# A change to a kernel

A Trainium2 kernel in raw Bass. Each change is traced through the code before it is run; then its result is given, and at the end why.

## The inputs

From the reference program:

~~~python
kernel_name = 'mk_gnn_resnorm_d2_gnn_r32_2d070c'
~~~

The reference program's inputs, by name, type and shape:

~~~text
x: float32 [3125, 64]
src: int32 [53125]
dst: int32 [53125]
edge_attr_3: float32 [53125, 3]
edge_attr_64: float32 [53125, 64]
L0_gnn_W: float32 [8, 64, 64]
L0_gnn_root: float32 [64, 64]
L0_gnn_gamma: float32 [64]
L0_gnn_beta: float32 [64]
L1_gnn_W1: float32 [64, 128]
L1_gnn_b1: float32 [128]
L1_gnn_W2: float32 [128, 64]
L1_gnn_b2: float32 [64]
L1_gnn_bn_gamma: float32 [64]
L1_gnn_bn_beta: float32 [64]
~~~

## The kernel

This version passes the check below. Parts that the changes do not touch are left out, as marked.

~~~python
import math
from contextlib import ExitStack
import concourse.bass as bass
from concourse import mybir
F32 = mybir.dt.float32
I32 = mybir.dt.int32
I16 = mybir.dt.int16
U8 = mybir.dt.uint8
F8 = mybir.dt.float8e4
BF16 = mybir.dt.bfloat16
ALU = mybir.AluOpType
ACT = mybir.ActivationFunctionType
AX = mybir.AxisListType
def gnn_two_layers(nc, x, src, dst, ea3, ea64, wk_d, root_d, gamma0, beta0,
                   w1_d, b1_d, w2_d, b2_d, gamma1, beta1, out):
    P = 128
    N, C = x.shape
# ... lines 18 to 21 left out
    SLOTS = 4
    CH = 8
    T = -(-E // (P * CH * SLOTS)) * CH * SLOTS
    NCH = T // CH
    AHEAD = 2 * SLOTS
    STEP = 2
# ... lines 28 to 31 left out
    ZW = KIN * WIN
# ... lines 33 to 35 left out
    PN = 125
    EVEN = PN // 16 * 16
    NT = N // PN
# ... lines 39 to 49 left out
    GROUP = 2
# ... lines 51 to 53 left out
    GPC = CH // GROUP
    NA = -(-(N + GWIN) // 4) * 4
    MB = 2
    MANY = 3
    KEPT = 4
    FEW_FROM = NCH - 2 * SLOTS
    TURN = MANY * SLOTS
    PAIRS_TURN = MANY
    TPA = 4
    AB = TPA * PN
    NAB = -(-N // AB)
    SPLIT = 3
    OVER_AT = 3
    WARM = 12
    TPP = 2 * TPA
    TAKEN = CH - 1
    TAKE_FROM, TAKE_TO = SLOTS - 1, NCH - 2 * SLOTS + 1
    TAKES = TAKE_TO - TAKE_FROM
    LEAD = 3
    assert (TAKE_TO - 1 - STEP) // STEP + 1 == (NCH - AHEAD) // STEP
    PARTS = 3
    HOTS = NT * P
    SHARP = 16384.0
    SHARES = {t: range(NT * (t - 1) // 6, NT * t // 6) for t in range(1, 7)}
    PIECES = (range(0, 7), range(7, 13), range(13, 19), range(19, NT))
    HIGH_BITS = -0x0F0F0F10
    COUNT_SCALE = 512.0
    NOWHERE = -8192.0
    MAGIC = 12582912.0
    EPS = 1e-5
    assert N == PN * NT and NB <= 4 and BLK == 4 and D == 3 and NK == 8 and NAB == 7 and NB * TPP >= NT > (NB - 1) * TPP
    assert NCH // STEP == NT + 1 and GPC == 4 and GPC % MANY == 1 and (FEW_FROM - 1 + GPC - 1) % MANY == 1 and FEW_FROM % STEP == 0
    assert all(N - (T - (FINAL - 2 * (NB - 1 - b)) * CH) * (WIN - 1) >= b * TPB * PN for b in range(1, NB))
    assert N - (T - FINAL * CH) * (WIN - 1) >= NE and 0 < NT - EARLY <= TPB
    assert NCH % SLOTS == 0 and TAKE_TO <= NCH - SLOTS and TAKE_TO * CH * P <= E
    assert 0 <= LASTROWS < TB and P == 2 * C and HID == P and FULL == T - 1 and GPC % MB == 0
    ctx = ExitStack()
    with ctx:
        def sb(name, shape, dt=F32):
            return ctx.enter_context(nc.sbuf_tensor(name, shape, dt))
        def sem(name):
            return ctx.enter_context(nc.semaphore(name))
        adj = sb("adj", [P, NT, NA], U8)
        src_col = sb("src_col", [P, T], I32)
        idx = sb("idx", [P, AHEAD * CH], I32)
        dst_col = sb("dst_col", [P, T])
# ... lines 100 to 123 left out
        whot = sb("whot", [P, 2, CH, ZW])
# ... lines 125 to 129 left out
        xs = sb("xs", [P, NT, PARTS * C], BF16)
        late = xs[:, :, :].rearrange("p t c -> p (t c)").bitcast(F32)
# ... lines 132 to 149 left out
        hots = [u[0:PN, N - (2 - b) * (HOTS // 4):N - (1 - b) * (HOTS // 4)].bitcast(F8) for b in range(2)]
        made = z_sb[0:TAKES, :, :, :, :].rearrange("p b t k w -> p (b t k w)")
        src_taken = made[:, HOTS // 4:HOTS // 4 + P].bitcast(I32)
        made = made[:, 0:HOTS // 4].bitcast(U8)
        above = whot[0:TAKES, :, :, :].rearrange("p s t w -> p (s t w)")[:, 0:HOTS // 2].bitcast(I16)
# ... lines 155 to 180 left out
        sq = whot[0:PN, :, :, :].rearrange("p s t w -> p (s t w)")[:, 0:NT * C].rearrange("p (t c) -> p t c", c=C)
# ... lines 182 to 191 left out
        unused = sb("unused", [PN, 1])
        fold = sb("fold", [P, C])
        cnt_rows = sb("cnt_rows", [TPB, PN])
        ln_sum = sb("ln_sum", [PN, NT])
        ln_sq_sum = sb("ln_sq_sum", [PN, NT])
        ln_std = sb("ln_std", [PN, NT])
        ln_rstd = sb("ln_rstd", [PN, NT])
        over = h.rearrange("p t c -> p (t c)").bitcast(I32)[:, 0:NA // 4]
        over_f = sq.rearrange("p t c -> p (t c)")[:, 0:NA // 4]
        over_row = sb("over_row", [PN, 1])
        fb_idx = sb("fb_idx", [P, 1], I32)
        fb_rel = sb("fb_rel", [P, 2])
        fb_hot = sb("fb_hot", [P, RW])
        fb_whot = rows[:, 1, :, :].rearrange("p t c -> p (t c)")[:, 0:CH * ZW].rearrange(
            "p (t k w) -> p t k w", k=KIN, w=WIN)
        table = basis[0:PN, :, :].rearrange("p t k -> p (t k)").bitcast(BF16)[:, 0:NT * SPLIT * C].rearrange(
            "p (t c) -> p t c", c=SPLIT * C)
        h_c = basis[:, :, :].rearrange("p t k -> p (t k)")[:, 0:NB * AB].rearrange("p (q n) -> p q n", q=NB)
        x1_dram = nc.dram_tensor("x1_scratch", (N, C), F32).ap()
# ... lines 211 to 217 stand in the diff
        missed_ps = ps[0:1, 3, 2 * RW + C:2 * RW + C + 1]
        xt_ps, xroot_ps = ps[0:C, 2, 2 * RW:2 * RW + PN], ps[0:PN, 3, 2 * RW:2 * RW + C]
        pads_set = sem("pads_set")
        src_loaded, dst_loaded, ea3_loaded = sem("src_loaded"), sem("dst_loaded"), sem("ea3_loaded")
        x_loaded, weights_loaded = sem("x_loaded"), sem("weights_loaded")
        late_loaded = sem("late_loaded")
        src_taken_loaded, codes_stored = sem("src_taken_loaded"), sem("codes_stored")
# ... lines 225 to 231 stand in the diff
        ends_f_ready = sem("ends_f_ready")
        SRC, DST = 1, 2
        turned = sem("turned")
        ends_ready, basis_in = sem("ends_ready"), sem("basis_in")
        SRC_COL, BASE_F, BASE, DST_COL = 1, 2, 3, 4
        rel_ready, beyond_ready = sem("rel_ready"), sem("beyond_ready")
        base_spread, missed_ready, missed_summed, flag_ready = (
            sem("base_spread"), sem("missed_ready"), sem("missed_summed"), sem("flag_ready"))
        over_ready, over_summed, over_flag_ready = sem("over_ready"), sem("over_summed"), sem("over_flag_ready")
        xt_turned, xt_ready, xroot_done, xroot_ready = (
            sem("xt_turned"), sem("xt_ready"), sem("xroot_done"), sem("xroot_ready"))
        idx_ready, idx_loaded = sem("idx_ready"), sem("idx_loaded")
        begun = sem("begun")
        gathered = [[sem(f"gathered{s}{half}") for half in "ab"] for s in range(SLOTS)]
# ... lines 246 to 252 stand in the diff
        agg_done, adj_kept = sem("agg_done"), sem("adj_kept")
        fb_ea, fb_z, fb_zsb, fb_done = sem("fb_ea"), sem("fb_z"), sem("fb_zsb"), sem("fb_done")
        fb_fetched = [sem("fb0_fetched"), sem("fb1_fetched")]
        fb_idx_ready = [sem("fb0_idx_ready"), sem("fb1_idx_ready")]
        fb_w, fb_t = [sem("fb0_w"), sem("fb1_w")], [sem("fb0_t"), sem("fb1_t")]
        fb_step, fb_added = [sem("fb0_step"), sem("fb1_step")], [sem("fb0_added"), sem("fb1_added")]
        counts_loaded, early_folded, early_step, early_summed = (
            [sem(f"{n}{e}") for e in range(2)] for n in (
                "counts_loaded", "early_folded", "early_step", "early_summed"))
        mean_ready, early_centred, early_squared, early_sq_summed = (
            [sem(f"{n}{e}") for e in range(2)] for n in (
                "mean_ready", "early_centred", "early_squared", "early_sq_summed"))
        squares_begun = sem("squares_begun")
        fold_ready, counted, folded = sem("fold_ready"), sem("counted"), sem("folded")
        var_known = sem("var_known")
        h_ready = sem("h_ready")
        h_summed = sem("h_summed")
        sq_summed = sem("sq_summed")
# ... lines 271 to 299 left out
        def bank_of(phase, g):
            return g % MB if phase is None else (phase + g) % MANY
# ... lines 302 to 339 left out
        def _(sp):
# ... lines 341 to 362 left out
                                 ).then_inc(cols_loaded, 16)
            def load_ea(c, s):
                sp.wait_ge(z_done, c * 2 + 2)
                sp.dma_start(rows[:, s, :, C:P], ea64_full[:, bass.ds(c * CH, CH), :]).then_inc(ea_loaded[s], 16)
            def load_x(n):
                sp.wait_ge(xt_turned, n)
                sp.sem_inc(begun, 1)
                sp.dma_start(x_now[:, :], x[bass.ds(n * PN, PN), :]).then_inc(x_copied, 16)
            def load_codes(c, par):
                sp.dma_start(codes[par], codes_dram[bass.ds(c - TAKE_FROM, 1), :].to_broadcast([P, HOTS])
                             ).then_inc(codes_loaded[par], 16)
            for s in range(SLOTS):
                load_ea(s, s)
            sp.wait_ge(codes_stored, 16)
            load_codes(TAKE_FROM, TAKE_FROM % 2)
            def load_chunk(i, s, taken_too=True):
                c = i * SLOTS + s
                load_ea(c, s)
# ... lines 381 to 387 stand in the diff
                for s in range(SLOTS):
                    load_chunk(i, s)
            for c in range(TAKE_TO // SLOTS * SLOTS, NCH - SLOTS):
                load_chunk(c // SLOTS, c % SLOTS, taken_too=(c < TAKE_TO))
            def load_counts(e, b):
                ts = bank_tiles(0, b)
                if b >= 2:
                    sp.wait_ge(early_folded[e], b - 1)
                sp.dma_start(cnt_rows[:, :], agg[0:1, 1, ts[0] * PN:(ts[-1] + 1) * PN].rearrange(
                    "o (t p) -> o t p", p=PN)).then_inc(counts_loaded[e], 16)
            sp.wait_ge(added, reached(1) * CH + 2 * CH)
            load_counts(0, 1)
            for s in range(SLOTS - 1):
                load_chunk(NCH // SLOTS - 1, s, taken_too=False)
# ... lines 402 to 408 stand in the diff
            for low in (0, C):
                sp.dma_start(w1[low:low + C, :], w1_d).then_inc(late_loaded, 16)
            sp.dma_start(w2[:, :], w2_d).then_inc(late_loaded, 16)
            for n, v in enumerate((gamma0, beta0)):
                sp.dma_start(vecs[:, n, :], v.rearrange("(a c) -> a c", a=1).to_broadcast([PN, C])
                             ).then_inc(late_loaded, 16)
            sp.wait_ge(z_done, NCH * 2)
            sp.dma_start(rows[0:REST, SLOTS - 1, CH - 1, C:P], ea64[FULL * P:E, :]).then_inc(ea_rest_loaded, 16)
            sp.wait_ge(ea_rest_loaded, 16)
            sp.dma_start(rows[:, SLOTS - 1, 0:CH - 1, C:P], ea64_full[:, FULL - CH + 1:FULL, :]).then_inc(
                ea_loaded[SLOTS - 1], 16)
            sp.wait_ge(added, reached(3) * CH + 2 * CH)
            load_counts(0, 3)
            sp.wait_ge(flag_ready, 1)
            flag = sp.value_load(missed_any[0:1, 0:1], min_val=0, max_val=1 << 30)
            with sp.If(flag > 0):
                sp.wait_ge(agg_done, 1)
                with sp.Fori(0, FULL) as t:
# ... lines 427 to 441 left out
        def _(pool):
# ... lines 443 to 448 left out
            def gather_chunk(r, n, in_step=True, last=False, one_taken=True):
                c, s = r * AHEAD + n, n % SLOTS
                if isinstance(r, int) and r == 0 and n < STEP:
# ... lines 452 to 455 left out
                for t in range(TAKEN if one_taken else CH):
                    if in_step and t % GROUP == 0:
                        pool.wait_ge(m_ready, c * GPC + (t // GROUP + 1 - LEAD * GPC))
# ... lines 459 to 465 left out
            for c in range(SLOTS):
                gather_chunk(0, c, in_step=False, one_taken=(c >= TAKE_FROM))
# ... lines 468 to 491 left out
        def _(pe):
# ... lines 493 to 511 left out
            def turn_x():
                nc.tensor.transpose(xt_ps, x_now[:, :], ident[0:PN, 0:PN]).then_inc(xt_turned, 1)
            def through_root(j):
                pe.wait_ge(xt_ready, j + 1)
                nc.tensor.matmul(xroot_ps, xt[:, :], root[:, :], start=True, stop=True).then_inc(xroot_done, 1)
            ALL = slice(0, CH)
            def count_pairs(c, g, n, par, phase):
                t = g * GROUP + n
                if n == 0:
                    if t % (CH // 2) == 0:
                        pe.wait_ge(oh_ready, c * 2 + (t // (CH // 2) + 1))
                    pe.wait_ge(adj_kept, c * GPC + (g + 1 + KEPT - (MB if phase is None else MANY)))
                return nc.tensor.matmul(m_ps[0:PN, bank_of(phase, g), 0:PAIRS], ohp[:, par, t, :], pair[:, par, t, :],
                                        start=(n == 0), stop=(n == GROUP - 1), skip_group_check=True)
            def carry_over(c, g, par, bank):
                t = g * GROUP + GROUP - 1
                at = pe.value_load(bass.AP(turn, offset=c * GPC + g, ap=[[G, 1], [1, 1]]))
                nc.tensor.matmul(
                    m_ps[0:PN, bank, 0:PAIRS].rearrange("p (j w) -> p j w", w=GWIN)[:, :, 0],
                    ohp[:, par, t, :],
                    bass.AP(pair, offset=at + (par * CH + t) * PAIRS, ap=[[2 * CH * PAIRS, P], [GWIN, NT]]),
                    start=False, stop=True, skip_group_check=True).then_inc(m_ready, 1)
            def sums_of(rows_of, par, first, ts):
                return sum_banks[rows_of, par, first + ts.start * WIN:first + ts.stop * WIN]
            def sum_ea(par, z_of, ts=ALL):
                nc.tensor.matmul(sums_of(slice(C, P), par, RW, ts), ident[:, C:P], z_of[:, ts, NK, :],
                                 start=True, stop=True)
            def through_kernels(par, z_of, ready, ts=ALL):
                for k in range(NK):
                    low = C * (k % 2)
                    last = nc.tensor.matmul(sums_of(slice(low, low + C), par, 0, ts), wk[:, k, :], z_of[0:C, ts, k, :],
                                            start=(k < 2), stop=(k >= NK - 2))
                last.then_inc(ready, 1)
            def count_edges(par, hot_of, ts=ALL):
                return nc.tensor.matmul(sums_of(slice(0, C), par, RW, ts), upper_halves(ones[:, 0:C]),
                                        upper_halves(hot_of)[:, ts, NK * WIN:ZW], start=True, stop=True)
# ... lines 548 to 561 stand in the diff
                return i * (GATHERED - 16) + (GATHERED - 16 * (s >= TAKE_FROM))
            pe.wait_ge(weights_loaded, 48)
            pe.wait_ge(t_ready, 2)
            count_pairs(0, 0, 0, 0, phase_of(0))
            count_pairs(0, 0, 1, 0, phase_of(0)).then_inc(m_ready, 1)
            def chunk(i, s, phase, next_phase, first=False, turns=True, one_taken=True, takes_next=True,
                      sums_missed=False):
                c, par = i * SLOTS + s, s % 2
                prev, two = 1 - par, i * (SLOTS // STEP) + s // STEP
                for t in range(CH):
                    g, n = t // GROUP, t % GROUP
                    if g + 1 < GPC:
                        count_pairs(c, g + 1, n, par, phase)
                    else:
                        count_pairs(i * SLOTS + (s + 1), 0, n, prev, next_phase)
                    if n == GROUP - 1:
                        carry_over(c, g, par, bank_of(phase, g + 1) if g + 1 < GPC else bank_of(next_phase, 0))
                    half = t // (CH // 2)
                    if takes_next and t in SHARES:
                        take_rows(i * SLOTS + (s + 1), prev, t)
                    if t == 0:
                        pe.wait_ge(ea_loaded[s], i * 16 + 16)
                        pe.wait_ge(whot_ready, c + 1)
                    if t % (CH // 2) == 0:
                        pe.wait_ge(gathered[s][half], second_half(i, c, s) if half else i * GATHERED + GATHERED)
                        pe.wait_ge(zsb_ready, c * 2 + (half + 1))
                    if one_taken and t == TAKEN:
                        pe.wait_ge(taken_kept, c - (TAKE_FROM - 1))
                    at = (t % (CH // 2)) * ZW
                    last = nc.tensor.matmul(z_ps[:, half, at:at + ZW], rows[:, s, t, :], whot[:, par, t, :],
                                            start=True, stop=True)
                    if t % (CH // 2) == CH // 2 - 1:
                        last.then_inc(z_done, 1)
                    if t == CH // 2 - 1 and not first:
                        pe.wait_ge(zsb_ready, c * 2 + 2)
                        if par == 0:
                            pe.wait_ge(xroot_ready, two + 1)
                        else:
                            pe.wait_ge(xt_ready, two + 1)
                        sum_ea(prev, z_sb[:, prev, :, :, :])
                        through_kernels(prev, z_sb[:, prev, :, :, :], t_ready)
# ... lines 603 to 609 stand in the diff
                                     start=True, stop=True).then_inc(missed_summed, 1)
                if turns:
                    if par == 0:
                        turn_x()
                    else:
                        through_root(two)
            def fold_early(e, b):
                ts = bank_tiles(0, b)
                pe.wait_ge(fold_ready, 1)
                if b >= 2:
                    pe.wait_ge(early_summed[e], b - 1)
                if e == 0:
                    pe.wait_ge(added, reached(b) * CH + 2 * CH)
                for k, j in enumerate(ts):
                    nc.tensor.matmul(ps[0:PN, 7, k * C:(k + 1) * C], agg[:, 0, j * PN:(j + 1) * PN], fold[:, :],
                                     start=True, stop=True)
                pe.wait_ge(counts_loaded[e], 16 * b)
                nc.tensor.transpose(ps[0:PN, 7, TPB * C:TPB * C + TPB], cnt_rows[:, :], ident[0:TPB, 0:TPB]
                                    ).then_inc(early_folded[e], 1)
# ... lines 629 to 640 left out
            def last_chunk(i, s):
                c, half_of = i * SLOTS + s, CH // 2
                z_of, hot_of = z_sb[:, 1, :, :, :], whot[:, 1, :, :]
                def products(ts, bank):
                    for t in range(ts.start, ts.stop):
                        at = (t - ts.start) * ZW
                        last = nc.tensor.matmul(z_ps[:, bank, at:at + ZW], rows[:, s, t, :], whot[:, 1, t, :],
# ... lines 648 to 665 left out
                count_edges(1, hot_of, half)
# ... lines 667 to 670 left out
                for n in range(2):
                    ts = slice(half_of + n * STEP, half_of + (n + 1) * STEP)
                    count_edges(2 + n, hot_of, ts)
# ... lines 674 to 681 left out
            for s in range(SLOTS):
                if s == TAKE_FROM - 1:
                    pe.wait_ge(xs_left, 2)
                chunk(0, s, phase_of(s), phase_of(s + 1), first=(s == 0), one_taken=(s >= TAKE_FROM),
                      takes_next=(s >= TAKE_FROM - 1))
# ... lines 687 to 690 left out
            for c in range(SLOTS + TURNS * TURN, NCH - 1):
                chunk(c // SLOTS, c % SLOTS, phase_of(c), phase_of(c + 1), turns=(c < NCH - STEP), one_taken=(c < TAKE_TO),
                      takes_next=(c + 1 < TAKE_TO), sums_missed=(c == FEW_FROM - 3))
# ... lines 694 to 700 left out
            with pe.If(flag > 0):
                pe.wait_ge(agg_done, 1)
                with pe.Fori(0, T) as t:
                    with pe.Fori(0, NR) as r:
# ... lines 705 to 715 left out
                        count_edges(0, fb_whot[:, :, :, :].rearrange("p w k n -> p w (k n)"))
# ... lines 717 to 764 left out
            for b in range(NAB):
# ... lines 766 to 769 left out
                if b == OVER_AT:
                    pe.wait_ge(over_ready, 1)
                    nc.tensor.matmul(ps[0:1, 7, 0:1], missed_row[:, 0:1], ones[:, 0:1], start=True, stop=False)
                    nc.tensor.matmul(ps[0:1, 7, 0:1], over_row[:, 0:1], ones[0:PN, 0:1],
# ... lines 774 to 826 left out
        def _(act):
            with nc.allow_non_contiguous_dma(reason="the first chunk's list of indices"):
                act.dma_start(idx[:, 0:CH], src[0:CH * P].rearrange("(t p) -> p t", p=P)).then_inc(idx_loaded, 16)
            act.dma_start(src_taken, src[TAKE_FROM * CH * P:TAKE_TO * CH * P].rearrange(
# ... lines 831 to 844 left out
            for j in range(NT):
                last = nc.scalar.activation(above[:, j * P:(j + 1) * P], src_taken, ACT.Relu,
                                            bias=tile_starts[0:TAKES, j:j + 1])
            last.then_inc(prepared, 1)
            act.wait_ge(prepared, ABOVE)
            nc.scalar.activation(made, above, ACT.Relu, scale=-1.0, bias=top[0:TAKES, 0:1]).then_inc(prepared, 1)
            act.wait_ge(prepared, CODES)
            act.dma_start(codes_dram, made).then_inc(codes_stored, 16)
            def xs_part(n):
                return xs[0:PN, :, n * C:(n + 1) * C]
# ... lines 855 to 857 left out
            def keep_x(i):
                act.wait_ge(xt_turned, i + 1)
                nc.scalar.copy(xt[:, :], xt_ps).then_inc(xt_ready, 1)
            def make_hots(i, par, piece):
# ... lines 862 to 866 left out
                if piece == len(PIECES) - 1:
                    last.then_inc(hots_ready, 1)
            def keep_xroot(i):
                act.wait_ge(xroot_done, i + 1)
                nc.scalar.copy(xroot[:, bass.ds(i, 1), :].rearrange("p t c -> p (t c)"), xroot_ps
                               ).then_inc(xroot_ready, 1)
            def keep_pairs(c, g, phase):
                start = act.value_load(bass.AP(base, offset=c * CH + g * GROUP, ap=[[T, 1], [1, 1]]))
                act.wait_ge(m_ready, c * GPC + (g + 1))
                act.wait_ge(adj_kept, c * GPC + (g + KEPT))
# ... lines 877 to 892 left out
            def two_chunks(i, phases, first=False, final=False, takes=range(STEP), lays=True):
                for par in range(STEP):
                    c = i * STEP + par
                    for g in range(GPC):
# ... lines 897 to 905 left out
                        elif g == GPC // 2:
# ... lines 907 to 943 left out
            nc.scalar.activation(unused[:, :], eps[0:PN, :], ACT.Sqrt)
# ... lines 945 to 989 left out
            nc.scalar.activation(unused[:, :], eps[0:PN, :], ACT.Sqrt)
# ... lines 991 to 997 left out
            nc.scalar.activation(unused[:, :], eps[0:PN, :], ACT.Sqrt)
# ... lines 999 to 1038 left out
                if k < NB:
                    square(1, k)
                if k >= 1 and len(bank_tiles(1, k - 1)) > TPA:
                    act.wait_ge(ln_rstd_ready[1], k)
                    for j in bank_tiles(1, k - 1)[TPA:]:
                        last = nc.scalar.activation(res[:, j, :], h[:, j, :], ACT.Copy, scale=ln_rstd[:, j:j + 1])
                    last.then_inc(out_act_ready, 1)
        @block.vector
        def _(dve):
            steps = [0]
            def then_wait(instruction):
                steps[0] += 1
                instruction.then_inc(dve_step, 1)
                dve.wait_ge(dve_step, steps[0])
            nc.vector.memset(zero[:, :], 0.0).then_inc(zero_ready, 1)
            nc.vector.memset(src_rows[0:TB, BLK - 1, :], 0).then_inc(pads_set, 1)
            nc.vector.memset(dst_rows[0:TB, BLK - 1, :], int(NOWHERE)).then_inc(pads_set, 1)
            nc.vector.memset(ea3_rows[0:TB, BLK - 1, :, :], 0.0).then_inc(pads_set, 1)
            nc.vector.memset(ones[:, :], 1.0).then_inc(ones_ready, 1)
# ... lines 1058 to 1064 stand in the diff
            nc.vector.tensor_scalar(tile_starts[:, :], iota_i[:, 0:NT], -float(PN), 1.0, ALU.mult, ALU.add
                                    ).then_inc(zero_ready, 1)
            nc.vector.tensor_copy(iota_h[:, :], iota_i[:, 0:PAIRS]).then_inc(zero_ready, 1)
            nc.vector.memset(basis[:, :, NK], 1.0)
            nc.vector.memset(basis[:, T:T + STEP * CH, 0:NK], 0.0)
            nc.vector.memset(comb[:, T:T + STEP * CH], -1.0)
            nc.vector.memset(srcp[:, T:T + STEP * CH], 0.0)
# ... lines 1072 to 1078 stand in the diff
            nc.vector.tensor_copy(src_rows_f[:, 0:BLK - 1, :], src_rows[:, 0:BLK - 1, :])
            nc.vector.tensor_copy(src_rows_f[0:TB, BLK - 1, :], src_rows[0:TB, BLK - 1, :]).then_inc(ends_f_ready, 1)
            dve.wait_ge(dst_loaded, 48)
            nc.vector.tensor_copy(dst_rows_f[:, 0:BLK - 1, :], dst_rows[:, 0:BLK - 1, :])
            nc.vector.tensor_copy(dst_rows_f[0:TB, BLK - 1, :], dst_rows[0:TB, BLK - 1, :]).then_inc(ends_f_ready, 1)
            dve.wait_ge(turned, SRC)
            nc.vector.tensor_copy(srcf[:, :], ps[:, 4, 0:T])
            nc.vector.tensor_copy(src_col[:, 0:T], ps[:, 4, 0:T]).then_inc(ends_ready, 1)
            dve.wait_ge(turned, DST)
            nc.vector.tensor_copy(base_f[0:1, 0:T], ps[0:1, 5, 0:T]).then_inc(ends_ready, 1)
            nc.vector.tensor_copy(base[0:1, 0:T], ps[0:1, 5, 0:T]).then_inc(ends_ready, 1)
            nc.vector.tensor_copy(dst_col[:, :], ps[:, 5, 0:T]).then_inc(ends_ready, 1)
            dve.wait_ge(ends_ready, SRC_COL)
            then_wait(nc.vector.tensor_scalar(srcj[:, :], srcf[:, :], 1.0 / PN, -0.496, ALU.mult, ALU.add))
            then_wait(nc.vector.tensor_scalar(srcj[:, :], srcj[:, :], MAGIC, -MAGIC, ALU.add, ALU.add))
            nc.vector.scalar_tensor_tensor(out=srcp[:, 0:T], in0=srcj[:, :], scalar=-float(PN), in1=srcf[:, :],
                                           op0=ALU.mult, op1=ALU.add)
            dve.wait_ge(ends_ready, BASE_F)
            dve.wait_ge(ends_ready, DST_COL)
# ... lines 1098 to 1103 left out
            nc.vector.scalar_tensor_tensor(out=comb[:, 0:T], in0=srcj[:, :], scalar=float(GWIN),
                                           in1=in_group[:, :], op0=ALU.mult, op1=ALU.add)
# ... lines 1106 to 1108 left out
            then_wait(nc.vector.tensor_scalar(turn[0:1, :], group_steps[0:1, 0:G], 0.0, float(GWIN - 1), ALU.max, ALU.min))
            for d in range(D):
                dve.wait_ge(turned, DST + d + 1)
                last = nc.vector.tensor_scalar(w_lohi[:, d, :, 1], ps[:, (0, 1, 7)[d], 0:T], 0.0, 1.0,
                                               ALU.max, ALU.min)
            last.then_inc(basis_in, 1)
            dve.wait_ge(basis_in, 1)
            then_wait(nc.vector.tensor_scalar(w_lohi[:, :, :, 0], w_lohi[:, :, :, 1], -1.0, 1.0, ALU.mult, ALU.add))
            for hi in range(2):
                last = nc.vector.tensor_tensor(w_pair[:, :, 2 * hi:2 * hi + 2], w_lohi[:, 0, :, :],
                                               w_lohi[:, 1, :, hi:hi + 1].to_broadcast([P, T, 2]), ALU.mult)
            then_wait(last)
            for hi in range(2):
                last = nc.vector.tensor_tensor(basis[:, 0:T, 4 * hi:4 * hi + 4], w_pair[:, :, :],
                                               w_lohi[:, 2, :, hi:hi + 1].to_broadcast([P, T, 4]), ALU.mult)
            then_wait(last)
            def each(v, n):
                return v.rearrange("p (t a) -> p t a", a=1).to_broadcast([P, v.shape[-1], n])
            def place_edges(c):
# ... lines 1128 to 1135 stand in the diff
                    hot[:, :, :].rearrange("p t (a w) -> p t a w", a=1).to_broadcast([P, CH, KIN, WIN]),
                    basis[:, bass.ds(c * CH, CH), :].rearrange("p t (k a) -> p t k a", a=1
                                                               ).to_broadcast([P, CH, KIN, WIN]),
                    ALU.mult).then_inc(whot_ready, 1)
            def build_pairs(c, par, half):
                for t in range(half * CH // 2, (half + 1) * CH // 2):
                    nc.vector.tensor_scalar(pair[:, par, t, :], iota_h[:, :], comb[:, bass.ds(c * CH + t, 1)], None,
                                            ALU.is_equal)
            def build_node(c, par, t):
                one_hot = nc.vector.tensor_scalar(ohp[:, par, t, :], iota_h[:, 0:PN], srcp[:, bass.ds(c * CH + t, 1)],
                                                  None, ALU.is_equal)
                if t % (CH // 2) == CH // 2 - 1:
                    one_hot.then_inc(oh_ready, 1)
            def starts_of(c, ts):
                return [dve.value_load(bass.AP(base, offset=c * CH + t, ap=[[T, 1], [1, 1]])) for t in ts]
            def add_window(c, par, start, t):
                view = bass.AP(agg, offset=start, ap=[[2 * NPAD, P], [NPAD, 2], [1, WIN]])
                dve.wait_ge(added, c * CH + (t + 2 * CH))
                nc.vector.tensor_tensor(
                    view, view, sum_banks[:, par, 0:2 * RW].rearrange("p (a w) -> p a w", a=2)[:, :, t * WIN:(t + 1) * WIN],
                    ALU.add).then_inc(added, 1)
            def add_windows(c, par, at, ts=range(CH), later=0):
                dve.wait_ge(t_ready, c + (3 + later))
                for t in ts:
                    add_window(c, par, at[t], t)
            dve.wait_ge(agg_cleared, 1)
            nc.vector.memset(adj[0:PN, :, N:NA], 0).then_inc(adj_kept, KEPT)
            dve.wait_ge(zero_ready, 5)
            dve.wait_ge(ends_ready, BASE)
            dve.wait_ge(prepared, CODES)
            then_wait(nc.vector.tensor_copy(iota_p, iota_h[:, 0:WIN]))
            for c in range(STEP):
                for half in range(2):
                    build_pairs(c, c, half)
                    for t in range(half * CH // 2, (half + 1) * CH // 2):
                        build_node(c, c, t)
                place_edges(c)
                build_weights(c, c)
            def xs_part(n):
                return xs[0:PN, :, n * C:(n + 1) * C]
            dve.wait_ge(prepared, XS_HI)
            nc.vector.scalar_tensor_tensor(out=x_rest, in0=x_raw, scalar=COUNT_SCALE, in1=xs_part(0), op0=ALU.mult,
# ... lines 1178 to 1187 stand in the diff
                    adds = not (first and par == 0)
                    if adds:
                        at = starts_of(before, range(0, 2))
                    dve.wait_ge(m_ready, c * GPC + (GPC // 2 + 1))
                    build_pairs(after, par, 0)
                    if adds:
                        at += starts_of(before, range(2, 4))
                        dve.wait_ge(t_ready, before + 3)
                    if keeps_flag and par == 0:
                        dve.wait_ge(missed_summed, 1)
                        nc.vector.tensor_copy(missed_any[0:1, 0:1], missed_ps).then_inc(flag_ready, 1)
                    for t in range(CH // 2):
                        if adds:
                            add_window(before, 1 - par, at[t], t)
                        build_node(after, par, t)
                    place_edges(after)
                    if adds:
                        at += starts_of(before, range(4, 5))
                    dve.wait_ge(m_ready, c * GPC + (GPC + 1))
                    if takes:
                        keep_taken(i, par)
                    build_pairs(after, par, 1)
                    if adds:
                        at += starts_of(before, range(5, 7))
                    for t in range(CH // 2, CH):
                        if adds:
                            add_window(before, 1 - par, at[t], t)
# ... lines 1215 to 1221 stand in the diff
                then_wait(nc.vector.tensor_scalar(real[:, :], dst_col[:, :], 0.0, None, ALU.is_ge))
                then_wait(nc.vector.scalar_tensor_tensor(out=missed[:, :], in0=rel[:, 0:T], scalar=0.0, in1=real[:, :],
                                                         op0=ALU.is_lt, op1=ALU.mult))
                then_wait(nc.vector.tensor_tensor(missed[:, :], missed[:, :], beyond[:, :], ALU.add))
            steps_of_tiles, steps_of_groups = beyond[0:1, :], real[0:1, 0:G]
            def check_steps():
                nc.vector.tensor_tensor(steps_of_tiles, base_f[0:1, 1:T + 1], base_f[0:1, 0:T], ALU.subtract)
                then_wait(nc.vector.tensor_tensor(steps_of_groups, base_f[0:1, GROUP:T + 1:GROUP], base_f[0:1, 0:T:GROUP],
                                                  ALU.subtract))
                for steps_in, n, bound, op in ((steps_of_tiles, T, 1, ALU.is_lt), (steps_of_tiles, T, WIN - 1, ALU.is_gt),
                                               (steps_of_groups, G, GWIN - 1, ALU.is_gt)):
                    then_wait(nc.vector.scalar_tensor_tensor(out=missed[0:1, 0:n], in0=steps_in, scalar=float(bound),
                                                             in1=missed[0:1, 0:n], op0=op, op1=ALU.add))
            def sum_missed():
                then_wait(nc.vector.tensor_tensor(missed[0:1, 0:1], missed[0:1, 0:1], base_f[0:1, 0:1], ALU.add))
                nc.vector.reduce_sum(missed_row[:, :], missed[:, :], axis=AX.X).then_inc(missed_ready, 1)
            two_chunks(0, first=True, takes=False)
            dve.wait_ge(prepared, XS_MID)
            nc.vector.tensor_tensor(xs_part(2), x_rest, xs_part(1), ALU.subtract).then_inc(xs_left, 1)
            nc.vector.tensor_tensor(fold[:, :], ident[:, 0:C], ident[:, C:P], ALU.add).then_inc(fold_ready, 1)
# ... lines 1242 to 1246 left out
            def begin_early(e, b):
# ... lines 1248 to 1258 left out
                nc.vector.tensor_tensor(tiles_of(h_early, 0, b), tiles_of(h_early, 0, b), tiles_of(xroot, 0, b), ALU.add
                                        ).then_inc(early_step[e], 1)
                dve.wait_ge(early_step[e], 4 * b)
                nc.vector.tensor_reduce(early_sums[:, b - 1, :], tiles_of(h_early, 0, b).rearrange("p t c -> p c t"),
                                        AX.X, ALU.add).then_inc(early_summed[e], 1)
            def centre_early(e):
                dve.wait_ge(mean_ready[e], 1)
                for b in range(1, NB):
                    nc.vector.scalar_tensor_tensor(out=tiles_of(h_early, 0, b), in0=spread(ps[0:PN, 7, 0:C], 0, b),
                                                   scalar=-1.0 / NE, in1=tiles_of(h_early, 0, b), op0=ALU.mult,
                                                   op1=ALU.add).then_inc(early_centred[e], 1)
            def sum_early_squares(e, b):
                dve.wait_ge(early_squared[e], b)
                nc.vector.tensor_reduce(early_sums[:, b - 1, :], early_squares(b).rearrange("p t c -> p c t"),
                                        AX.X, ALU.add).then_inc(early_sq_summed[e], 1)
# ... lines 1274 to 1302 left out
            def all_ranges(t, layer, into, of):
                nc.vector.tensor_copy(fb_rel[:, 0:1], dst_col[:, bass.ds(t, 1)]).then_inc(fb_step[layer], 1)
                with dve.Fori(0, NR) as r:
# ... lines 1306 to 1321 left out
                    nc.vector.tensor_scalar(fb_rel[:, 0:1], fb_rel[:, 0:1], float(-RW), None, ALU.add)
                    dve.wait_ge(fb_t[layer], n + 1)
                    view = into(r)
                    nc.vector.tensor_tensor(view, view, of, ALU.add).then_inc(fb_added[layer], 1)
# ... lines 1326 to 1339 left out
            def sum_late(of, n, done):
                nc.vector.tensor_reduce(bank_sums[:, n, :], tiles_of(of, 0, 0).rearrange("p t c -> p c t"),
                                        AX.X, ALU.add).then_inc(done, 1)
# ... lines 1343 to 1345 left out
            def shift_all(b, shift):
                dve.wait_ge(scaled, b + 1)
                nc.vector.tensor_tensor(tiles_of(h, 0, b), tiles_of(h, 0, b), spread(shift, 0, b),
                                        ALU.add).then_inc(y_ready, 1)
            def sum_nodes(b):
                nc.vector.tensor_reduce(nodes_of(ln_sum, 0, b), tiles_of(h, 0, b), AX.X, ALU.add).then_inc(ln_summed, 1)
            def centre_nodes(layer, b):
                dve.wait_ge(ln_summed, b + 1)
                nc.vector.scalar_tensor_tensor(out=tiles_of(h, layer, b), in0=per_node(ln_sum, layer, b),
                                               scalar=-1.0 / C, in1=tiles_of(h, layer, b), op0=ALU.mult, op1=ALU.add
                                               ).then_inc(ln_centred[layer], 1)
            def sum_node_squares(layer, b):
                dve.wait_ge(ln_squared[layer], b + 1)
                nc.vector.tensor_reduce(nodes_of(ln_sq_sum, layer, b), tiles_of(sq, layer, b), AX.X, ALU.add
# ... lines 1360 to 1368 left out
            then_wait(nc.vector.scalar_tensor_tensor(out=tiles_of(h, 0, 0), in0=spread(ps[0:PN, 7, 0:C], 0, 0),
                                                     scalar=-1.0 / NE, in1=tiles_of(xroot, 0, 0), op0=ALU.mult, op1=ALU.add))
# ... lines 1371 to 1378 left out
            nc.vector.tensor_tensor(tiles_of(h, 0, 0), tiles_of(h, 0, 0), undivided[:, :, :], ALU.add).then_inc(h_ready, 1)
# ... lines 1380 to 1397 left out
            then_wait(nc.vector.tensor_tensor(mean_sq, mean_sq, vecs[:, 1, :], ALU.add))
            def add_relu(b):
                dve.wait_ge(y_ready, b + 1)
                nc.vector.scalar_tensor_tensor(out=tiles_of(x1, 0, b), in0=tiles_of(h, 0, b), scalar=0.0,
                                               in1=tiles_of(x_nm, 0, b), op0=ALU.max, op1=ALU.add
                                               ).then_inc(relu_added, 1)
            def add_exp(b):
                dve.wait_ge(relu_added, b + 1)
                dve.wait_ge(exp_ready, b + 1)
                nc.vector.scalar_tensor_tensor(out=tiles_of(h, 0, b), in0=tiles_of(sq, 0, b), scalar=1.0,
                                               in1=tiles_of(x1, 0, b), op0=ALU.min, op1=ALU.add
# ... lines 1409 to 1467 left out
            nc.vector.tensor_tensor(centring[:, :], centring[:, :], ident[:, :], ALU.add).then_inc(centring_ready, 1)
# ... lines 1469 to 1479 left out
            nc.vector.reduce_sum(over_row[:, :], over_f[:, :], axis=AX.X).then_inc(over_ready, 1)
# ... lines 1481 to 1491 left out
            for b in range(NAB):
                n = min(AB, N - b * AB)
                dve.wait_ge(adj_summed, b + 1)
                nc.vector.scalar_tensor_tensor(out=u[C:P, b * AB:b * AB + n], in0=ps[C:P, b, 0:n],
                                               scalar=COUNT_SCALE, in1=agg[C:P, 1, b * AB:b * AB + n],
                                               op0=ALU.mult, op1=ALU.add).then_inc(u_dve_ready, 1)
                if b < NB:
                    then_wait(nc.vector.tensor_reduce(nodes_of(ln_sum, 1, b), tiles_of(x1, 1, b), AX.X, ALU.add))
                    nc.vector.scalar_tensor_tensor(out=tiles_of(x_nm, 1, b), in0=per_node(ln_sum, 1, b), scalar=-1.0 / C,
                                                   in1=tiles_of(x1, 1, b), op0=ALU.mult, op1=ALU.add
# ... lines 1502 to 1514 left out
            nc.vector.tensor_scalar(var_eps[:, :], ps[:, 7, 2:3], ps[:, 7, 2:3], EPS, ALU.mult, ALU.add
# ... lines 1516 to 1520 left out
            nc.vector.scalar_tensor_tensor(out=shift_c[:, :], in0=ps[:, 7, 0:1], scalar=scale_c[:, 0:1], in1=cols[:, 2:3],
                                           op0=ALU.mult, op1=ALU.add).then_inc(shift_ready, 1)
            dve.wait_ge(shift_ready, 1)
            for q in range(0, NB, 2):
                nc.vector.tensor_scalar(by_channel(q), by_channel(q), scale_c[:, 0:1], shift_c[:, 0:1], ALU.mult, ALU.add
                                        ).then_inc(scaled_dve, 1)
            def add_x1(q):
                ts = bank_tiles(1, q)
                dve.wait_ge(y_turned, q + 1)
                if len(ts) == TPP:
                    def by_half(v):
                        return tiles_of(v, 1, q).rearrange("p (a i) c -> p a i c", a=2)
                    nc.vector.tensor_tensor(
                        by_half(h), ps[0:PN, turned_bank(q), 0:TPP * C].rearrange("p (i a c) -> p a i c", a=2, c=C),
                        by_half(x_nm), ALU.add).then_inc(ln_centred[1], 1)
                else:
                    nc.vector.tensor_tensor(h[:, ts[0], :], ps[0:PN, turned_bank(q), 0:C], x_nm[:, ts[0], :], ALU.add
# ... lines 1538 to 1569 left out
~~~

## The check

Each version is built for the chip and then run in the instruction-level simulator with its race detector on. The run must end, and the outputs must be finite and agree with the reference within bounds. A version can fail by a data race, a semaphore race, a deadlock, NaN or inf, wrong values, a read of memory that it has not written, or a refusal by the build. The simulator fills memory that was never written with NaN and refuses most reads of bytes that still belong to an earlier tile.

## Change 1, to the kernel above

~~~diff
--- before.py
+++ after.py
@@ -211,7 +211,7 @@
         codes_dram = nc.dram_tensor("codes_scratch", (TAKES, HOTS), U8).ap()
         ps = ctx.enter_context(nc.psum_tensor("ps", [P, 8, 512], F32))
         z_ps, t_ps, m_ps = ps[:, 0:2, :], ps[:, 2:4, :], ps[:, 4:4 + MANY, :]
-        taken_ps = ps[:, 7, 0:PARTS * C]
+        taken_ps = [ps[:, 7, b * PARTS * C:(b + 1) * PARTS * C] for b in range(2)]
         sum_banks = ps[:, 2:6, :]
         hot = fb_hot[:, :].rearrange("p (t w) -> p t w", w=WIN)
         iota_p = tile_starts[:, 0:WIN]
@@ -225,7 +225,7 @@
         prepared = sem("prepared")
         ABOVE, CODES, XS_HI, XS_MID = 1, 2, 3, 4
         codes_loaded = [sem("codes_loaded0"), sem("codes_loaded1")]
-        hots_ready, taken, taken_kept = sem("hots_ready"), sem("taken"), sem("taken_kept")
+        hots_ready, taken_kept = sem("hots_ready"), sem("taken_kept")
         xs_left = sem("xs_left")
         pool_step = sem("pool_step")
         ident_ready, iota_ready, ones_ready = sem("ident_ready"), sem("iota_ready"), sem("ones_ready")
@@ -246,7 +246,6 @@
         ea_loaded = [sem(f"ea_loaded{s}") for s in range(SLOTS)]
         ea_rest_loaded = sem("ea_rest_loaded")
         hot_ready, whot_ready, oh_ready = sem("hot_ready"), sem("whot_ready"), sem("oh_ready")
-        whot_used = sem("whot_used")
         z_done, zsb_ready = sem("z_done"), sem("zsb_ready")
         t_ready, added = sem("t_ready"), sem("added")
         m_ready = sem("m_ready")
@@ -381,7 +380,7 @@
                 if s % STEP == 0:
                     load_x(i * (SLOTS // STEP) + (s // STEP - 1))
                 if taken_too:
-                    sp.wait_ge(taken, c - TAKE_FROM)
+                    sp.wait_ge(m_ready, (c - STEP) * GPC + 1)
                     sp.sem_inc(begun, 1)
                     load_codes(c, s % 2)
             with sp.Fori(1, TAKE_TO // SLOTS) as i:
@@ -402,7 +401,6 @@
                 if s == 1:
                     sp.wait_ge(added, reached(2) * CH + 2 * CH)
                     load_counts(0, 2)
-            sp.wait_ge(taken, TAKES + 1)
             sp.wait_ge(taken_kept, TAKES)
             for at in (slice(0, EVEN), slice(EVEN, PN)):
                 sp.dma_start(x_nm[at], node_major(x)[at]).then_inc(late_loaded, 16)
@@ -548,14 +546,12 @@
             def take_rows(c, par, t):
                 if t == min(SHARES):
                     pe.wait_ge(hots_ready, c - (TAKE_FROM - 1))
-                    if not isinstance(c, int) or c > TAKE_FROM:
-                        pe.wait_ge(taken_kept, c - TAKE_FROM)
+                    if not isinstance(c, int) or c > TAKE_FROM + 1:
+                        pe.wait_ge(taken_kept, c - TAKE_FROM - 1)
                     pe.sem_inc(begun, 1)
                 for j in SHARES[t]:
-                    last = nc.tensor.matmul(taken_ps, hots[par][:, j * P:(j + 1) * P], xs[0:PN, j, :],
+                    nc.tensor.matmul(taken_ps[par], hots[par][:, j * P:(j + 1) * P], xs[0:PN, j, :],
                                             start=(j == 0), stop=(j == NT - 1))
-                if t == max(SHARES):
-                    last.then_inc(taken, 1)
             def second_half(i, c, s):
                 if isinstance(c, int):
                     return sum(16 * (CH // 2 - (TAKE_FROM <= n < TAKE_TO)) for n in range(s, c + 1, SLOTS))
@@ -603,7 +599,7 @@
                 if turns and par == 0:
                     pe.wait_ge(x_copied, two * 16 + 16)
                 pe.wait_ge(added, c * CH + CH)
-                count_edges(par, whot[:, par, :, :]).then_inc(whot_used, 1)
+                count_edges(par, whot[:, par, :, :])
                 if sums_missed:
                     pe.wait_ge(missed_ready, 1)
                     nc.tensor.matmul(missed_ps, missed_row[:, 0:1], ones[:, 0:1],
@@ -1058,7 +1054,7 @@
             nc.vector.memset(eps[:, :], EPS).then_inc(eps_ready, 1)
             nc.vector.memset(base_f[0:1, T:T + 1], float(N))
             nc.vector.memset(fb_rel[:, :], 0.0).then_inc(z_done, 2 * SLOTS)
-            nc.vector.memset(unused[:, :], 0.0).then_inc(taken, 1)
+            nc.vector.memset(unused[:, :], 0.0)
             nc.vector.memset(top[:, :], PN + 1.0).then_inc(zero_ready, 1)
             dve.wait_ge(iota_ready, 2)
             nc.vector.tensor_scalar(own[:, :], own_i[:, :], SHARP, 0.64, ALU.mult, ALU.add).then_inc(zero_ready, 1)
@@ -1072,7 +1068,7 @@
             nc.vector.memset(rel[:, T:T + STEP * CH], -1.0)
             nc.vector.memset(fb_hot[:, :], 0.0).then_inc(added, 2 * CH)
             nc.vector.memset(ln_sq_sum[:, :], 0.0).then_inc(zsb_ready, 2)
-            nc.vector.memset(over_row[:, :], 0.0).then_inc(whot_used, 1)
+            nc.vector.memset(over_row[:, :], 0.0)
             nc.vector.memset(ln_sum[:, :], 0.0).then_inc(xroot_ready, 1)
             nc.vector.memset(t_ps, 0.0).then_inc(t_ready, 2)
             dve.wait_ge(src_loaded, 48)
@@ -1128,8 +1124,12 @@
                 dve.wait_ge(whot_ready, c)
                 nc.vector.tensor_tensor(hot[:, :, :], iota_p.rearrange("p (a w) -> p a w", a=1).to_broadcast([P, CH, WIN]), each(rel[:, bass.ds(c * CH, CH)], WIN), ALU.is_equal
                                         ).then_inc(hot_ready, 1)
-            def build_weights(c, par):
-                dve.wait_ge(whot_used, c)
+            def build_weights(c, par, turned_in=None):
+                if turned_in is not None:
+                    if par == 0:
+                        dve.wait_ge(xt_turned, turned_in)
+                    else:
+                        dve.wait_ge(xroot_done, turned_in)
                 dve.wait_ge(hot_ready, c + 1)
                 nc.vector.tensor_tensor(
                     whot[:, par, :, :].rearrange("p t (k w) -> p t k w", k=KIN),
@@ -1178,10 +1178,9 @@
                                            op1=ALU.subtract).then_inc(xs_left, 1)
             def keep_taken(i, par):
                 c, slot = i * STEP + (par + 1), ((i + par) & 1) * 2 + (1 - par)
-                dve.wait_ge(taken, c - (TAKE_FROM - 2))
                 nc.vector.tensor_reduce(
                     bass.AP(rows, offset=slot * (CH * P) + TAKEN * P, ap=[[SLOTS * CH * P, P], [1, C]]),
-                    taken_ps.rearrange("p (n c) -> p c n", n=PARTS), AX.X, ALU.add).then_inc(taken_kept, 1)
+                    taken_ps[1 - par].rearrange("p (n c) -> p c n", n=PARTS), AX.X, ALU.add).then_inc(taken_kept, 1)
             def two_chunks(i, first=False, takes=True, keeps_flag=False):
                 for par in range(STEP):
                     c, after, before = i * STEP + par, i * STEP + (par + STEP), i * STEP + (par - 1)
@@ -1215,7 +1214,7 @@
                         build_node(after, par, t)
                         if adds and t == CH // 2:
                             at += starts_of(before, range(7, 8))
-                    build_weights(after, par)
+                    build_weights(after, par, i + 1)
             def check_tiles():
                 dve.wait_ge(rel_ready, 1)
                 dve.wait_ge(beyond_ready, 1)
~~~

### Trace

**Step 1. The hunks in order.**
- `taken_ps` becomes two views of PSUM bank 7: columns 0 to 191 and 192 to 383, with C = 64 and PARTS = 3.
- Semaphore `taken` is dropped.
- Semaphore `whot_used` is dropped.
- `load_chunk` waits on `m_ready` at `(c - STEP) * GPC + 1` before `load_codes`.
- SP drops `taken, TAKES + 1` ahead of the `x_nm` load.
- `take_rows` waits on `taken_kept` one take later, writes `taken_ps[par]` and drops its increment.
- `count_edges` in `chunk` drops its increment.
- Two memsets drop their increments.
- `build_weights` takes `turned_in` and waits on `xt_turned` or `xroot_done`.
- `keep_taken` drops its wait and reads `taken_ps[1 - par]`.
- `two_chunks` on DVE passes `i + 1`.

**Step 2. Space and operands.**
P = 2 * C and P = 128 give C = 64. The two views end at column 384, and a bank holds 512 fp32 values. Each matmul writes 192 columns inside one bank, which is legal. DVE reads PSUM and writes SBUF rows, as before.

**Step 3. Is the half read the half written?**
PE in chunk 2 (s = 2, par = 0, prev = 1) runs `take_rows(3, 1, t)`, which writes `taken_ps[1]`. DVE at i = 1, par = 0 keeps c = 3 from `taken_ps[1 - 0]`. In PE chunk 3, prev = 0, so take 4 writes `taken_ps[0]`; DVE at i = 1, par = 1 reads `taken_ps[0]`. The halves match.

**Step 4. Does DVE read a finished take?**
`m_ready` gets 1 from the opening pair, then one per `carry_over` at t = 1, 3, 5, 7. In chunk 2 the carry at t = 7 brings it to 13. DVE with c = 2 waits `c * GPC + (GPC + 1)` = 13 just before `keep_taken`. `SHARES` has keys 1 to 6, so the take's last matmul is issued at t = 6, ahead of that carry. The Trainium skill's TensorE page says that matmuls start and complete in program order, so that carry's increment covers the take. The removed `taken` wait is replaced soundly.

**Step 5. Are `codes` and `hots` free when reloaded?**
Reloading for c = 5 reuses the par 1 buffers of take 3, which PE consumes in chunk 2. The new wait is (5 - 2) * 4 + 1 = 13, again chunk 2's carry at t = 7, so take 3 is over. For c = 4 the wait is 9, at the end of chunk 1, with no earlier user of that half. In general the wait for c ends at chunk c - 3's t = 7, after take c - 2. The body of `make_hots` is left out.

Could the new wait close a cycle? Between the old increment at t = 6 and the carry at t = 7, PE issues one z matmul, the second `count_pairs` (n = 1, no waits) and a value load. The wait on `taken_kept` at `t == TAKEN` comes after the carry. No new dependency is added.

**Step 6. The `x_nm` load.**
`taken_kept` at TAKES means every take was reduced, and by step 4 each reduction follows its take's matmuls. The dropped wait was implied.

**Step 7. The `whot` reuse.**
The old wait for chunk c + 2 was `whot_used >= c + 2`: one initial increment plus chunks 0 to c. Now, for par 0, `xt_turned >= i + 1` is met by `turn_x` of chunk 2i, issued after its `count_edges` and all its z matmuls. For par 1, `xroot_done >= i + 1` comes from `through_root(i)` after the same work in chunk 2i + 1. PE order covers both. The priming calls pass no `turned_in`, and their buffers are fresh.

At the end, turns stop at c = NCH - 2, so `xt_turned` reaches NT = NCH / 2 - 1. The DVE iteration i = NT - 1 needs NT, which is met. An iteration i = NT would have needed `whot_used` = NCH + 1 before, which the printed increments never reach.

One new dependency remains: in the chunk with `sums_missed`, the turn comes after PE's wait on `missed_ready`. DVE must therefore have run `sum_missed` before that iteration's last `build_weights`. The call site is left out, so this stays undecided.

**Step 8. Can two takes share bank 7 safely?**
Before, take c waited for `taken_kept` at c - TAKE_FROM, so every earlier reduction was done. Now it waits for c - 4, and only if c > 4. For take 4 there is no `taken_kept` wait at all. For take 5 the wait is 1: only the reduction of take 3.

Consider take 4 in PE chunk 3 at t = 1 against DVE reducing take 3. DVE begins that reduction once `m_ready` is 13, at chunk 2's t = 7. PE then has one z matmul, the tail `count_edges`, `turn_x`, chunk 3's t = 0 and, at t = 1, `count_pairs` and `carry_over` ahead of take 4's first write.

Do other waits on that path order the two?
- `added >= c * CH + CH` at c = 2 asks for 24, of which 16 are initial: the windows of chunk 0.
- `whot_ready >= 4` at chunk 3's t = 0 needs weights of chunk 3, built in DVE's c = 1 iteration, before `keep_taken` of c = 2.
- `oh_ready` for chunk 3 comes from that same iteration.
- `hots_ready >= 1 + (4 - 3)` comes from ACT; no printed line makes ACT wait on `taken_kept`.
- `zsb_ready`, `gathered`, `ea_loaded` and `adj_kept` show no tie to this reduction.
- The wait `taken_kept >= c - 2` comes only at t = 7, after all of take 4.

So take 4's matmuls into columns 0 to 191 of bank 7 and DVE's read of columns 192 to 383 of bank 7 are unordered, across the same 128 partitions. The Trainium skill's PSUM page says that a TensorE write and a VectorE read on one bank and quadrant collide even at disjoint columns, with an error and wrong data. The split gives separate bytes, not a separate bank.

**Step 9. Accumulation bits.**
Take c's `start` at j = 0 clears bits over the whole bank. Take c - 1 is already complete in PE order, so its sums are not resumed. No fault here.

**Step 10. Is the overlap repeated later?**
Take 6 in chunk 5 waits `taken_kept >= 2`, covering takes 3 and 4. The reduction of take 5 starts at the end of chunk 4, just before chunk 5's t = 1. The same pairing recurs until TAKE_TO.

**Step 11. Weighing.**
The semaphore substitutions of steps 4 to 7 hold by PE order, save the unseen `sum_missed` placement, which would be met many chunks later. The earliest and clearest fault is step 8: PE writes bank 7 while DVE may read it, from take 4 on. The forecast is a data race by a PSUM bank conflict between `take_rows` and `keep_taken`.

Verdict before the run: it fails with a data race (chance of passing: 14 in 100).

### Result

The version failed with a data race.

~~~text
PsumBankConflict: PSUM bank conflict (core 0): DVE READ(ps) and the earlier PE WRITE(ps) both use PSUM bank 7, partitions 0-31, and nothing orders them: the earlier instruction is PE instruction #146 and engine DVE is only synchronized with PE instructions through #130.
Prior Instruction I-1475 :  PE Matmult out=[dt.float32@ps_set+3584:[[4096, 128], [1, 192]]] in=[dt.bfloat16@xs_set+1152:[[4800, 125], [1, 192]], dt.float8e4@u_set+6868:[[12500, 125], [1, 128]]] start_tensor_calc=False stop_tensor_calc=False tile_size=(128, 128) tile_position=(0, 0) 
Current Instruction I-7234 : DVE TensorReduce wait:S[m_ready]>=13 out=[dt.float32@rows_set+3968:[[4096, 128], [1, 64]]] in=[dt.float32@ps_set+3776:[[4096, 128], [1, 64], [64, 3]]] op=AluOpType.add axis=AxisListType.X  update:S[taken_kept]++1
~~~

## Trying a fix

Step 8 found it: PE #146 writes take 4 at `ps_set+3584`; DVE, holding `m_ready` 13 and synchronized through #130, reads take 3 at 3776, both bank 7. `take_rows` must again wait for the preceding reduction; no other bank is visibly free.

~~~diff
--- before.py
+++ after.py
@@ -547,6 +547,6 @@
                 if t == min(SHARES):
                     pe.wait_ge(hots_ready, c - (TAKE_FROM - 1))
-                    if not isinstance(c, int) or c > TAKE_FROM + 1:
-                        pe.wait_ge(taken_kept, c - TAKE_FROM - 1)
+                    if not isinstance(c, int) or c > TAKE_FROM:
+                        pe.wait_ge(taken_kept, c - TAKE_FROM)
                     pe.sem_inc(begun, 1)
                 for j in SHARES[t]:
~~~

Take 4 now needs `taken_kept` at 1, and each later take needs its predecessor's reduction, so bank 7 has one user at a time. DVE reduces after the previous chunk's last carry, which does not need the new take, so no cycle arises. The two dropped semaphores stay dropped. The remaining risk is the left-out `sum_missed` call: `xroot_done` now follows the wait on `missed_ready`. It likely runs early enough, so a pass is expected. Chance of passing: 85 in 100.

The patched version passed the check.

The run confirms that the restored `taken_kept` wait cures the conflict in the simulator; the patched version was not run on a chip. It gives up the overlap of one take with the reduction of the one before, so the second half of `taken_ps` now serves no purpose and could be folded back. The forecast's placement of `sum_missed` was a guess at left-out lines; the pass shows no deadlock there. The increment of `xroot_done` followed PE's wait on `missed_ready` before the change too; new is that `build_weights` waits on `xroot_done`.

## Why change 1 failed

The rule that decides the case goes by bank and quadrant, not by column: the Trainium skill's PSUM page states it, and the simulator enforces it. Before the change, the wait `pe.wait_ge(taken_kept, c - TAKE_FROM)` held each take after the first until its predecessor was reduced. On a chip the harm comes when the two accesses overlap in time: that page reports a collision error and wrong read data.

The trace in hindsight. Step 8 decided it, with the remark that the split "gives separate bytes, not a separate bank"; step 4's count of 13 holds too. One sentence of step 5 is too wide: "No new dependency is added" does not hold for c = 4. Its old wait, `taken` at 1, was met by the memset's increment, while the new wait of 9 lasts until chunk 1's end. That closes no cycle and is not the fault. In step 7, "their buffers are fresh" is false: `above` is a view of `whot`, which ACT writes and reads first. The wait `dve.wait_ge(prepared, CODES)` ahead of the priming calls orders the two, and the change leaves it alone.

Step 7's open doubt, the placement of `sum_missed`, rested on left-out lines. The patched version keeps the new waits in `build_weights` and ends without a deadlock, so the doubt did not come true. It also keeps the waits on `m_ready` that replaced `taken`, so the substitutions of steps 4 to 6 are borne out together with it, though no run tested these substitutions one by one.

To carry over. When a PSUM buffer is split in two so that PE may fill one half while DVE reads the other, check that the halves lie in different banks (or quadrants). Disjoint columns of one bank and quadrant still need a wait between the two engines.
